# LSTM–GRU residual kernel: start-up work before the first time step, reassigned across engines and DMA queues

A Trainium2 kernel in raw Bass, reviewed for correctness before it was run.

## The reference

~~~python
import numpy as np
import jax
import jax.numpy as jnp
def _softmax(x, axis=-1):
    return jax.nn.softmax(x, axis=axis)
def _gelu(x):
    return jax.nn.gelu(x, approximate=True)
def _silu(x):
    return jax.nn.silu(x)
def _sigmoid(x):
    return jax.nn.sigmoid(x)
def _layernorm(x, axis=-1, eps=1e-05):
    m = jnp.mean(x, axis=axis, keepdims=True)
    v = jnp.var(x, axis=axis, keepdims=True)
    return (x - m) / jnp.sqrt(v + eps)
def _scatter_add(tgt, idx, src, axis=0):
    return tgt.at[idx].add(src)
def _segment_sum(src, seg, n):
    return jax.ops.segment_sum(src, seg, n)
kernel_name = 'mk_cond_resid_d2_seqx_r8_6e0e97'
def setup_inputs(seed: int=0):
    np.random.seed(seed)
    _w = jnp.asarray
    def _rec_inputs():
        import jax
        import jax.numpy as jnp
        _rk = jax.random.key(seed)
        x = -0.000125 + 0.9999 * jax.random.normal(jax.random.fold_in(_rk, 1), (32, 32, 128), jnp.float32)
        _lenS = 32 - jax.random.randint(jax.random.fold_in(_rk, 7), (32,), 0, max(1, 32 // 4) + 1, jnp.int32)
        _lenS2 = 32 - jax.random.randint(jax.random.fold_in(_rk, 8), (32,), 0, max(1, 32 // 4) + 1, jnp.int32)
        cond_1024 = -0.00493535 + 1.00056 * jax.random.normal(jax.random.fold_in(_rk, 11), (32, 128), jnp.float32)
        return (x, cond_1024)
    x, cond_1024 = _rec_inputs()
    def _L0_cond_setup():
        import jax, jax.numpy as jnp
        import numpy as np
        import math
        N, T, D, H = (64, 64, 128, 128)
        key = jax.random.key(seed)
        k1, k2, k3, k4 = jax.random.split(key, 4)
        x = jax.random.normal(k1, (N, T, D), dtype=jnp.float32)
        h0 = jax.random.normal(k2, (N, H), dtype=jnp.float32)
        Wx = jax.random.normal(k3, (D, 4 * H), dtype=jnp.float32) / math.sqrt(D)
        Wh = jax.random.normal(k4, (H, 4 * H), dtype=jnp.float32) / math.sqrt(H)
        b = jnp.zeros((4 * H,), dtype=jnp.float32)
        return {'x': x, 'h0': h0, 'Wx': Wx, 'Wh': Wh, 'b': b}
    _L0_cond_all = _L0_cond_setup()
    _L0_cond_in = {k: v for k, v in _L0_cond_all.items() if k in ('Wx', 'Wh', 'b')}
    del _L0_cond_all
    def _L1_cond_setup():
        import jax, jax.numpy as jnp
        import numpy as np
        B, T, D_IN, V_IN, E = (64, 128, 128, 128, 128)
        key = jax.random.key(seed)
        ks = jax.random.split(key, 16)
        s = 0.01
        return {'video': jax.random.normal(ks[0], (B, V_IN), jnp.float32), 'seq': jax.random.normal(ks[1], (B, T, D_IN), jnp.float32), 'W_z': jax.random.normal(ks[2], (D_IN, E), jnp.float32) * s, 'U_z': jax.random.normal(ks[3], (E, E), jnp.float32) * s, 'C_z': jax.random.normal(ks[4], (V_IN, E), jnp.float32) * s, 'b_z': jnp.zeros((E,), jnp.float32), 'W_r': jax.random.normal(ks[5], (D_IN, E), jnp.float32) * s, 'U_r': jax.random.normal(ks[6], (E, E), jnp.float32) * s, 'C_r': jax.random.normal(ks[7], (V_IN, E), jnp.float32) * s, 'b_r': jnp.zeros((E,), jnp.float32), 'W': jax.random.normal(ks[8], (D_IN, E), jnp.float32) * s, 'U': jax.random.normal(ks[9], (E, E), jnp.float32) * s, 'C': jax.random.normal(ks[10], (V_IN, E), jnp.float32) * s, 'b': jnp.zeros((E,), jnp.float32)}
    _L1_cond_all = _L1_cond_setup()
    _L1_cond_in = {k: v for k, v in _L1_cond_all.items() if k in ('W_z', 'U_z', 'C_z', 'b_z', 'W_r', 'U_r', 'C_r', 'b_r', 'W', 'U', 'C', 'b')}
    del _L1_cond_all
    return {'x': x, 'cond_1024': cond_1024, 'L0_cond_Wx': _L0_cond_in['Wx'], 'L0_cond_Wh': _L0_cond_in['Wh'], 'L0_cond_b': _L0_cond_in['b'], 'L1_cond_W_z': _L1_cond_in['W_z'], 'L1_cond_U_z': _L1_cond_in['U_z'], 'L1_cond_C_z': _L1_cond_in['C_z'], 'L1_cond_b_z': _L1_cond_in['b_z'], 'L1_cond_W_r': _L1_cond_in['W_r'], 'L1_cond_U_r': _L1_cond_in['U_r'], 'L1_cond_C_r': _L1_cond_in['C_r'], 'L1_cond_b_r': _L1_cond_in['b_r'], 'L1_cond_W': _L1_cond_in['W'], 'L1_cond_U': _L1_cond_in['U'], 'L1_cond_C': _L1_cond_in['C'], 'L1_cond_b': _L1_cond_in['b']}
def reference(x, cond_1024, L0_cond_Wx, L0_cond_Wh, L0_cond_b, L1_cond_W_z, L1_cond_U_z, L1_cond_C_z, L1_cond_b_z, L1_cond_W_r, L1_cond_U_r, L1_cond_C_r, L1_cond_b_r, L1_cond_W, L1_cond_U, L1_cond_C, L1_cond_b):
    import jax
    import jax.numpy as jnp
    def _L0_cond_ref(x, h0, Wx, Wh, b):
        import jax, jax.numpy as jnp
        import numpy as np
        import math
        N, T, D, H = (64, 64, 128, 128)
        Hdim = h0.shape[1]
        xW = jnp.einsum('ntd,dg->ntg', x, Wx) + b
        def step(carry, xw_t):
            prev_h, prev_c = carry
            a = xw_t + prev_h @ Wh
            i = jax.nn.sigmoid(a[:, :Hdim])
            f = jax.nn.sigmoid(a[:, Hdim:2 * Hdim])
            o = jax.nn.sigmoid(a[:, 2 * Hdim:3 * Hdim])
            g = jnp.tanh(a[:, 3 * Hdim:])
            next_c = f * prev_c + i * g
            next_h = o * jnp.tanh(next_c)
            return ((next_h, next_c), next_h)
        c0 = jnp.zeros_like(h0)
        _, hs = jax.lax.scan(step, (h0, c0), jnp.swapaxes(xW, 0, 1))
        return jnp.swapaxes(hs, 0, 1)
    def _L1_cond_ref(video, seq, W_z, U_z, C_z, b_z, W_r, U_r, C_r, b_r, W, U, C, b):
        import jax, jax.numpy as jnp
        import numpy as np
        B, T, D_IN, V_IN, E = (64, 128, 128, 128, 128)
        vz = video @ C_z + b_z
        vr = video @ C_r + b_r
        vh = video @ C + b
        xz = jnp.einsum('btd,de->bte', seq, W_z)
        xr = jnp.einsum('btd,de->bte', seq, W_r)
        xh = jnp.einsum('btd,de->bte', seq, W)
        def step(h, xs):
            xzt, xrt, xht = xs
            z = jax.nn.sigmoid(xzt + h @ U_z + vz)
            r = jax.nn.sigmoid(xrt + h @ U_r + vr)
            hh = jnp.tanh(xht + r * h @ U + vh)
            h_new = (1.0 - z) * h + z * hh
            return (h_new, h_new)
        h0 = jnp.zeros((seq.shape[0], U.shape[0]), seq.dtype)
        xs = (jnp.swapaxes(xz, 0, 1), jnp.swapaxes(xr, 0, 1), jnp.swapaxes(xh, 0, 1))
        _, out_t = jax.lax.scan(step, h0, xs)
        return jnp.swapaxes(out_t, 0, 1)
    x = x + _L0_cond_ref(x, cond_1024, L0_cond_Wx, L0_cond_Wh, L0_cond_b)
    x = x + _L1_cond_ref(cond_1024, x, L1_cond_W_z, L1_cond_U_z, L1_cond_C_z, L1_cond_b_z, L1_cond_W_r, L1_cond_U_r, L1_cond_C_r, L1_cond_b_r, L1_cond_W, L1_cond_U, L1_cond_C, L1_cond_b)
    return x
_drawn_inputs = setup_inputs
def setup_inputs(seed=0):
    import zlib
    import numpy as np
    out = dict(_drawn_inputs(seed))
    spreads = {'L0_cond_b': (0.0, 0.1),
     'L1_cond_b_z': (0.0, 2.0),
     'L1_cond_b_r': (0.0, 2.0),
     'L1_cond_b': (0.0, 0.1)}
    factors = {'L1_cond_W_z': 8.0,
     'L1_cond_U_z': 64.0,
     'L1_cond_C_z': 8.0,
     'L1_cond_W_r': 31.05,
     'L1_cond_U_r': 200.0,
     'L1_cond_C_r': 21.71,
     'L1_cond_U': 7.479}
    for name, (base, spread) in spreads.items():
        noise = np.random.default_rng([zlib.crc32(name.encode()), seed]).standard_normal(out[name].shape)
        drawn = base * np.exp(spread * noise) if base else spread * noise
        out[name] = jnp.asarray(drawn.astype(out[name].dtype))
    for name, factor in factors.items():
        out[name] = (out[name] * factor).astype(out[name].dtype)
    return out
~~~

## The kernel before

This version passed the check below.

~~~python
import concourse.bass as bass
from concourse import mybir
from contextlib import ExitStack
F32 = mybir.dt.float32
BF16 = mybir.dt.bfloat16
F16 = mybir.dt.float16
ALU = mybir.AluOpType
ACT = mybir.ActivationFunctionType
def lstm_then_gru_residual(nc, x, cond, Wx, Wh, b, W_z, U_z, C_z, b_z, W_r, U_r, C_r, b_r, W, U, C, b_h, out):
    N, T, D = x.shape
    P = 128
    assert D == P and Wx.shape[1] == 4 * P and T % 4 == 0 and 4 * N == P
    NG = 4
    L = NG * N
    TG = P // N
    Q = T // TG
    NP = T // 2
    LAG = 3
    FILL = 320
    FILL_C = 384
    BUSY = 8
    x_groups = x.rearrange("b (q t) d -> q t b d", t=TG)
    out_groups = out.rearrange("b (q t) d -> q t b d", t=TG)
    ctx = ExitStack()
    with ctx:
        def sb(name, shape, dt=F32):
            return ctx.enter_context(nc.sbuf_tensor(name, shape, dt))
        def bank(name):
            return ctx.enter_context(nc.psum_tensor(name, [P, 512], F32))
        def sem(name):
            return ctx.enter_context(nc.semaphore(name))
        ident = sb("ident", [P, P])
        x_rows = sb("x_rows", [P, Q, D])
        cond_rows = sb("cond_rows", [N, D])
        X2 = sb("X2", [P, T * N])
        condT = sb("condT", [P, N])
        Wx_raw = sb("Wx_raw", [P, NG * P])
        Wh_raw = sb("Wh_raw", [P, NG * P])
        Wx_s = sb("Wx_s", [P, NG * P])
        condT_half = sb("condT_half", [P, N])
        Wh_part = sb("Wh_part", [P, 3, NG * P], BF16)
        Wh_left = sb("Wh_left", [P, 1, NG * P])
        gW_raw = sb("gW_raw", [P, 3, P])
        gU_raw = sb("gU_raw", [P, 3, P])
        gC = sb("gC", [P, 3, P])
        gW = sb("gW", [P, 3, P])
        gU = sb("gU", [P, 3, P])
        gb = sb("gb", [P, 3])
        V_rh = sb("V_rh", [P, 2, 2, N])
        V_z = sb("V_z", [P, 2, N])
        b_cols = sb("b_cols", [P, NG])
        b_wide = sb("b_wide", [P, TG, NG, N])
        gates = sb("gates", [P, 2, 5 * N])
        vu = sb("vu", [P, 2, 2 * N])
        th = sb("th", [P, 2, N])
        H = sb("H", [P, 4 * N])
        H_part = sb("H_part", [P, 2, 2, N], F16)
        X1 = sb("X1", [P, 4 * N])
        G = sb("G", [P, 8 * N])
        tr = sb("tr", [P, 2, N])
        tz = sb("tz", [P, 2, N])
        hh = sb("hh", [P, 2, N])
        RH = sb("RH", [P, 2, N])
        An = sb("An", [P, 2, N])
        Pz = sb("Pz", [P, 2, N])
        y_rows = sb("y_rows", [P, D])
        warm = sb("warm", [P, 1])
        busy = sb("busy", [P, P], BF16)
        lstm_ps = [bank("lstm_ps0"), bank("lstm_ps1")]
        rh_ps = [bank("rh_ps0"), bank("rh_ps1")]
        z_ps = [bank("z_ps0"), bank("z_ps1")]
        xT_ps = [rh_ps[0], z_ps[0], z_ps[1]]
        idle_ps = bank("idle_ps")
        XT_GROUPS = [(0, 1), (1, 4), (4, 8)]
        y_ps = bank("y_ps")
        cond_ps = y_ps
        x0_in = sem("x0_in")
        x_in = sem("x_in")
        cond_in = sem("cond_in")
        wx_in = sem("wx_in")
        wh_in = sem("wh_in")
        b_in = sem("b_in")
        gw_in = sem("gw_in")
        gu_in = sem("gu_in")
        gc_in = sem("gc_in")
        gb_in = sem("gb_in")
        ident_zero = sem("ident_zero")
        ident_ready = sem("ident_ready")
        opened = sem("opened")
        xT_ready = sem("xT_ready")
        condT_ps_ready = sem("condT_ps_ready")
        x2_ready = sem("x2_ready")
        condT_ready = sem("condT_ready")
        wx_ready = sem("wx_ready")
        wh_step = sem("wh_step")
        wh_left_ready = sem("wh_left_ready")
        wh_ready = sem("wh_ready")
        b_ready = sem("b_ready")
        gw_ready = sem("gw_ready")
        gu_ready = sem("gu_ready")
        v_ps_ready = sem("v_ps_ready")
        v_ready = sem("v_ready")
        lstm_seeded = sem("lstm_seeded")
        gru_seeded = sem("gru_seeded")
        warm_zero = sem("warm_zero")
        busy_zero = sem("busy_zero")
        c_ready = sem("c_ready")
        h_hi_ready = sem("h_hi_ready")
        h_ready = sem("h_ready")
        h_lo_ready = sem("h_lo_ready")
        g_ready = sem("g_ready")
        lstm_pre = sem("lstm_pre")
        gates_ready = sem("gates_ready")
        vu_ready = sem("vu_ready")
        th_ready = sem("th_ready")
        r_pre = sem("r_pre")
        z_pre = sem("z_pre")
        r_ready = sem("r_ready")
        z_ready = sem("z_ready")
        rh_ready = sem("rh_ready")
        hh_pre = sem("hh_pre")
        hh_ready = sem("hh_ready")
        pz_ready = sem("pz_ready")
        x1_ready = sem("x1_ready")
        x1_used = sem("x1_used")
        yx_done = sem("yx_done")
        yT_ready = sem("yT_ready")
        y_rows_ready = sem("y_rows_ready")
        out_done = sem("out_done")
        block = ctx.enter_context(nc.Block())
        def r_cols(g):
            return rh_ps[g // 2 % 2][:, g % 2 * 2 * N:g % 2 * 2 * N + N]
        def hh_cols(g):
            return rh_ps[g // 2 % 2][:, g % 2 * 2 * N + N:g % 2 * 2 * N + 2 * N]
        def z_cols(g):
            return z_ps[g // 2 % 2][:, g % 2 * N:g % 2 * N + N]
        def run_slots(slot):
            for t in range(T + LAG):
                slot(t)
        @block.sync
        def _(sp):
            sp.dma_start(x_rows[:, 0, :], x_groups[0]).then_inc(x0_in, 16)
            sp.dma_start(Wh_raw[:, :], Wh).then_inc(wh_in, 16)
            for j in range(TG):
                sp.dma_start(x_rows[j * N:(j + 1) * N, 1:Q, :],
                             x.rearrange("b (q t) d -> t b q d", t=TG)[j, :, 1:Q, :]).then_inc(x_in, 16)
            for j, w in enumerate((C_r, C_z, C)):
                sp.dma_start(gC[:, j, :], w).then_inc(gc_in, 16)
            for j, w in enumerate((b_r, b_z, b_h)):
                sp.dma_start(gb[:, j:j + 1], w.rearrange("(d a) -> d a", a=1)).then_inc(gb_in, 16)
            for j, w in enumerate((W_r, W_z, W)):
                sp.dma_start(gW_raw[:, j, :], w).then_inc(gw_in, 16)
            for j, w in enumerate((U_r, U_z, U)):
                sp.dma_start(gU_raw[:, j, :], w).then_inc(gu_in, 16)
            with sp.Fori(0, Q) as q:
                sp.wait_ge(y_rows_ready, q + 1)
                sp.dma_start(out_groups[bass.ds(q, 1)], y_rows[:, :]).then_inc(out_done, 16)
            sp.wait_ge(out_done, 16 * Q)
        @block.gpsimd
        def _(pool):
            nc.gpsimd.memset(ident[:, :], 0.0).then_inc(ident_zero, 1)
            pool.wait_ge(ident_zero, 1)
            nc.gpsimd.affine_select(out=ident[:, :], in_=ident[:, :], compare_op=ALU.not_equal, fill=1.0,
                                    base=0, pattern=[[-1, P]], channel_multiplier=1).then_inc(ident_ready, 1)
            pool.dma_start(b_cols[:, :], b.rearrange("(g d) -> d g", g=NG), allow_slow_non_contiguous=True).then_inc(b_in, 16)
            def slot(t):
                if t % 2 == 0 and 2 <= t <= T:
                    p = t // 2 - 1
                    pool.wait_ge(h_ready, 2 * p + 2)
                    if p in (0, 2, 8):
                        pool.wait_ge(x2_ready, 1 + (p > 0) + (p > 2))
                    if p >= 2:
                        pool.wait_ge(x1_used, p - 1)
                        pool.wait_ge(yx_done, p // 2)
                    c = 2 * p % 4 * N
                    nc.gpsimd.tensor_tensor(X1[:, c:c + 2 * N], X2[:, p * 2 * N:(p + 1) * 2 * N],
                                            H[:, c:c + 2 * N], ALU.add).then_inc(x1_ready, 1)
            run_slots(slot)
        @block.scalar
        def _(act):
            act.dma_start(Wx_raw[:, :], Wx).then_inc(wx_in, 16)
            act.dma_start(cond_rows[:, :], cond).then_inc(cond_in, 16)
            act.wait_ge(warm_zero, 1)
            nc.scalar.activation(warm[:, :], warm[:, :], ACT.Tanh)
            def seed_lstm(k):
                nc.scalar.copy(lstm_ps[k % 2][:, :], b_wide[:, :, :, :].rearrange("p t g n -> p (t g n)")
                               ).then_inc(lstm_seeded, 1)
            def seed_gru(p):
                nc.scalar.copy(rh_ps[p % 2][:, 0:4 * N], V_rh[:, :, :, :].rearrange("p t g n -> p (t g n)")
                               ).then_inc(gru_seeded, 1)
                nc.scalar.copy(z_ps[p % 2][:, 0:2 * N], V_z[:, :, :].rearrange("p t n -> p (t n)")
                               ).then_inc(gru_seeded, 1)
            act.wait_ge(b_ready, NG)
            act.wait_ge(opened, 2)
            seed_lstm(0)
            act.wait_ge(condT_ps_ready, 1)
            nc.scalar.mul(condT_half[:, :], cond_ps[:, 0:N], 0.5).then_inc(condT_ready, 1)
            nc.scalar.copy(condT[:, :], cond_ps[:, 0:N]).then_inc(condT_ready, 1)
            def x2_copy(i):
                a, e = XT_GROUPS[i]
                act.wait_ge(xT_ready, i + 1)
                nc.scalar.mul(X2[:, a * P:e * P], xT_ps[i][:, 0:(e - a) * P], 2.0).then_inc(x2_ready, 1)
            x2_copy(0)
            def wh_part(k, src, scale_ifo, scale_g):
                nc.scalar.mul(Wh_part[:, k, 0:3 * P], src[:, 0:3 * P], scale_ifo).then_inc(wh_step, 1)
                nc.scalar.mul(Wh_part[:, k, 3 * P:], src[:, 3 * P:], scale_g).then_inc(wh_step, 1)
            act.wait_ge(wh_in, 16)
            wh_part(0, Wh_raw, 0.25, 0.5)
            act.wait_ge(wh_left_ready, 2)
            wh_part(1, Wh_left[:, 0, :], 1.0, 1.0)
            def slot(t):
                g = t - LAG
                if t < T:
                    act.wait_ge(lstm_pre, t + 1)
                    nc.scalar.activation(gates[:, t % 2, 0:L], lstm_ps[t // TG % 2][:, t % TG * L:(t % TG + 1) * L],
                                         ACT.Tanh).then_inc(gates_ready, 1)
                if g >= 0:
                    act.wait_ge(r_pre, g + 1)
                    nc.scalar.activation(tr[:, g % 2, :], r_cols(g), ACT.Tanh).then_inc(r_ready, 1)
                if t < T:
                    act.wait_ge(c_ready, t + 2)
                    nc.scalar.activation(th[:, t % 2, :], gates[:, (t + 1) % 2, L:L + N], ACT.Tanh,
                                         scale=0.5).then_inc(th_ready, 1)
                if g >= 0:
                    act.wait_ge(z_pre, g + 1)
                    nc.scalar.activation(tz[:, g % 2, :], z_cols(g), ACT.Tanh).then_inc(z_ready, 1)
                    act.wait_ge(hh_pre, g + 1)
                    nc.scalar.activation(hh[:, g % 2, :], hh_cols(g), ACT.Tanh).then_inc(hh_ready, 1)
                if t < 2:
                    x2_copy(t + 1)
                if t == 0:
                    seed_lstm(1)
                if t == 1:
                    act.wait_ge(gw_in, 48)
                    nc.scalar.mul(gW[:, 0:2, :], gW_raw[:, 0:2, :], 0.25).then_inc(gw_ready, 1)
                    nc.scalar.mul(gW[:, 2, :], gW_raw[:, 2, :], 0.5).then_inc(gw_ready, 1)
                    act.wait_ge(v_ready, 3)
                    act.wait_ge(opened, 5)
                    seed_gru(0)
                if t == 2:
                    act.wait_ge(opened, 6)
                if t % 2 == 0 and 2 <= t < T:
                    if t >= 4:
                        act.wait_ge(hh_ready, t - 2)
                    seed_gru(t // 2)
                if t % TG == TG - 1 and t // TG + 2 < Q:
                    act.wait_ge(gates_ready, t + 1)
                    seed_lstm(t // TG + 2)
            run_slots(slot)
        @block.vector
        def _(dve):
            nc.vector.memset(busy[:, :], 0.0).then_inc(busy_zero, 1)
            nc.vector.memset(warm[:, :], 0.0).then_inc(warm_zero, 1)
            nc.vector.memset(gates[:, 0, L:L + N], 0.0).then_inc(c_ready, 1)
            nc.vector.memset(G[:, 7 * N:8 * N], 0.0).then_inc(g_ready, 1)
            def lstm_weights(dst, raw, arrived, ready):
                dve.wait_ge(arrived, 16)
                nc.vector.tensor_scalar(dst[:, 0:3 * P], raw[:, 0:3 * P], 0.25, None, ALU.mult).then_inc(ready, 1)
                nc.vector.tensor_scalar(dst[:, 3 * P:], raw[:, 3 * P:], 0.5, None, ALU.mult).then_inc(ready, 1)
            dve.wait_ge(b_in, 16)
            for g in range(NG):
                nc.vector.tensor_scalar(b_wide[:, :, g, :], b_cols[:, g:g + 1].rearrange("p (a b) -> p a b", a=1)
                                        .to_broadcast([P, TG, N]), 0.5 if g < 3 else 1.0, None,
                                        ALU.mult).then_inc(b_ready, 1)
            lstm_weights(Wx_s, Wx_raw, wx_in, wx_ready)
            def wh_split():
                dve.wait_ge(wh_step, 2)
                for c, e, f in ((0, 3 * P, 0.25), (3 * P, 4 * P, 0.5)):
                    nc.vector.scalar_tensor_tensor(out=Wh_left[:, 0, c:e], in0=Wh_raw[:, c:e], scalar=f,
                                                   in1=Wh_part[:, 0, c:e], op0=ALU.mult,
                                                   op1=ALU.subtract).then_inc(wh_left_ready, 1)
                dve.wait_ge(wh_step, 4)
                nc.vector.tensor_tensor(Wh_part[:, 2, :], Wh_left[:, 0, :], Wh_part[:, 1, :],
                                        ALU.subtract).then_inc(wh_ready, 1)
            wh_split()
            def v_setup():
                dve.wait_ge(gb_in, 48)
                dve.wait_ge(v_ps_ready, 1)
                for g, dst in enumerate((V_rh[:, :, 0, :], V_z[:, :, :], V_rh[:, :, 1, :])):
                    nc.vector.tensor_scalar(dst, cond_ps[:, 128 + g * N:128 + (g + 1) * N]
                                            .rearrange("p (a n) -> p a n", a=1).to_broadcast([P, 2, N]),
                                            gb[:, g:g + 1], 0.5 if g < 2 else 1.0,
                                            ALU.add, ALU.mult).then_inc(v_ready, 1)
            def stt(out_, in0, scalar, in1, op0, op1):
                return nc.vector.scalar_tensor_tensor(out=out_, in0=in0, scalar=scalar, in1=in1, op0=op0, op1=op1)
            def slot(t):
                g = t - LAG
                b_, gb_ = t % 2, g % 2
                hc, gc, gp = t % 4 * N, g % 8 * N, (g - 1) % 8 * N
                if t < T:
                    if t == 0:
                        dve.wait_ge(c_ready, 1)
                    dve.wait_ge(gates_ready, t + 1)
                    stt(vu[:, b_, :], gates[:, b_, 0:2 * N], 1.0, gates[:, b_, 3 * N:5 * N],
                        ALU.add, ALU.mult).then_inc(vu_ready, 1)
                if t < T:
                    dve.wait_ge(vu_ready, t + 1)
                    stt(gates[:, 1 - b_, L:L + N], vu[:, b_, N:2 * N], 0.5, vu[:, b_, 0:N],
                        ALU.mult, ALU.add).then_inc(c_ready, 1)
                if g >= 0:
                    dve.wait_ge(r_ready, g + 1)
                    stt(RH[:, gb_, :], tr[:, gb_, :], 1.0, G[:, gp:gp + N], ALU.add, ALU.mult).then_inc(rh_ready, 1)
                if t < T:
                    dve.wait_ge(th_ready, t + 1)
                    stt(H_part[:, b_, 0, :], gates[:, b_, 2 * N:3 * N], 1.0, th[:, b_, :],
                        ALU.add, ALU.mult).then_inc(h_hi_ready, 1)
                    stt(H[:, hc:hc + N], gates[:, b_, 2 * N:3 * N], 1.0, th[:, b_, :],
                        ALU.add, ALU.mult).then_inc(h_ready, 1)
                if g >= 0:
                    dve.wait_ge(z_ready, g + 1)
                    stt(An[:, gb_, :], tz[:, gb_, :], -1.0, G[:, gp:gp + N], ALU.add, ALU.mult)
                if t < T - 1:
                    dve.wait_ge(h_ready, t + 1)
                    nc.vector.tensor_tensor(H_part[:, b_, 1, :], H[:, hc:hc + N], H_part[:, b_, 0, :],
                                            ALU.subtract).then_inc(h_lo_ready, 1)
                if g >= 0:
                    dve.wait_ge(hh_ready, g + 1)
                    stt(Pz[:, gb_, :], tz[:, gb_, :], 1.0, hh[:, gb_, :], ALU.add, ALU.mult).then_inc(pz_ready, 1)
                if g >= 0:
                    dve.wait_ge(pz_ready, g + 1)
                    stt(G[:, gc:gc + N], An[:, gb_, :], -0.5, Pz[:, gb_, :], ALU.mult, ALU.add).then_inc(g_ready, 1)
                if t == 0:
                    v_setup()
                if t == 1:
                    dve.wait_ge(gu_in, 48)
                    nc.vector.tensor_scalar(gU[:, :, :], gU_raw[:, :, :], 0.25, None, ALU.mult).then_inc(gu_ready, 1)
                if t % TG == 3 and t >= 7:
                    y_out(t // TG - 1)
            def y_out(q):
                dve.wait_ge(yT_ready, q + 1)
                if q >= 1:
                    dve.wait_ge(out_done, 16 * q)
                nc.vector.tensor_scalar(y_rows[:, :], y_ps[:, 0:P], 0.5, None, ALU.mult).then_inc(y_rows_ready, 1)
            run_slots(slot)
            y_out(Q - 1)
        @block.tensor
        def _(pe):
            def mm(out_, lhsT, rhs):
                return nc.tensor.matmul(out_, lhsT, rhs, start=False, stop=False, skip_group_check=True)
            def x_transpose(i):
                a, e = XT_GROUPS[i]
                pe.wait_ge(x0_in if i == 0 else x_in, 16 if i == 0 else 16 * TG)
                for q in range(a, e):
                    last = nc.tensor.transpose(xT_ps[i][:, (q - a) * P:(q - a + 1) * P], x_rows[:, q, :], ident[:, :])
                last.then_inc(xT_ready, 1)
            def gate_cols(k, g):
                return lstm_ps[k % 2][:, :].rearrange("p (t w) -> p t w", t=TG)[:, :, g * N:(g + 1) * N]
            def lstm_x(k, g):
                mm(gate_cols(k, g), Wx_s[:, g * P:(g + 1) * P], X2[:, k * P:(k + 1) * P])
            def gru_x(p, j):
                a = 2 * p % 4 * N
                if j == 1:
                    dst = z_ps[p % 2][:, 0:2 * N]
                else:
                    dst = rh_ps[p % 2][:, 0:4 * N].rearrange("p (t w) -> p t w", t=2)[:, :, j // 2 * N:(j // 2 + 1) * N]
                return mm(dst, gW[:, j, :], X1[:, a:a + 2 * N])
            def zeros(bank_, cols=512):
                return nc.tensor.matmul(bank_[:, 0:cols], busy[:, :], busy[:, 0:1].to_broadcast([P, cols]),
                                        start=True, stop=True, skip_group_check=True)
            def keep_busy(n, cols=512):
                for _ in range(n):
                    zeros(idle_ps, cols)
            def open_bank(bank_):
                zeros(bank_).then_inc(opened, 1)
            pe.wait_ge(busy_zero, 1)
            open_bank(lstm_ps[0])
            open_bank(lstm_ps[1])
            keep_busy(BUSY)
            pe.wait_ge(ident_ready, 1)
            pe.wait_ge(cond_in, 16)
            nc.tensor.transpose(cond_ps[:, 0:N], cond_rows[:, :], ident[0:N, 0:N]).then_inc(condT_ps_ready, 1)
            x_transpose(0)
            keep_busy(2)
            pe.wait_ge(wx_ready, 2)
            pe.wait_ge(x2_ready, 1)
            pe.wait_ge(lstm_seeded, 1)
            for g in range(NG):
                lstm_x(0, g)
            pe.wait_ge(condT_ready, 2)
            pe.wait_ge(wh_in, 16)
            def recurrent(t, g, part, hpart):
                return mm(gate_cols(t // TG, g)[:, t % TG, :], Wh_part[:, part, g * P:(g + 1) * P],
                          H_part[:, (t - 1) % 2, hpart, :])
            def slot(t):
                k, s_ = t // TG, t % TG
                g = t - LAG
                if t == 0:
                    for gate in range(NG):
                        last = mm(gate_cols(0, gate)[:, 0, :], Wh_raw[:, gate * P:(gate + 1) * P],
                                  condT[:, :] if gate == 3 else condT_half[:, :])
                    last.then_inc(lstm_pre, 1)
                elif t < T:
                    if t == 1:
                        pe.wait_ge(wh_step, 4)
                        pe.wait_ge(wh_ready, 1)
                    pe.wait_ge(h_hi_ready, t)
                    for gate in range(NG):
                        for part in range(3):
                            recurrent(t, gate, part, 0)
                    pe.wait_ge(h_lo_ready, t)
                    for gate in range(NG):
                        for part in range(2):
                            last = recurrent(t, gate, part, 1)
                    last.then_inc(lstm_pre, 1)
                if t == 0:
                    x_transpose(1)
                    pe.wait_ge(gc_in, 48)
                    for j in range(3):
                        last = nc.tensor.matmul(cond_ps[:, 128 + j * N:128 + (j + 1) * N], gC[:, j, :], condT[:, :],
                                                start=(j == 0), stop=True, skip_group_check=True)
                    last.then_inc(v_ps_ready, 1)
                if t == 1:
                    x_transpose(2)
                if t == 0:
                    keep_busy(2)
                if t == 1:
                    pe.wait_ge(x2_ready, 2)
                    open_bank(rh_ps[0])
                    open_bank(rh_ps[1])
                    open_bank(z_ps[0])
                if t == 2:
                    pe.wait_ge(x2_ready, 3)
                    open_bank(z_ps[1])
                if t % 2 == 0 and 2 <= t <= T:
                    p = t // 2 - 1
                    if p == 0:
                        pe.wait_ge(gw_ready, 2)
                    pe.wait_ge(gru_seeded, 2 * p + 2)
                    pe.wait_ge(x1_ready, p + 1)
                    gru_x(p, 0)
                if s_ == 1 and t > TG:
                    y_x1(k - 1)
                if s_ == 3:
                    if k + 1 < Q:
                        lstm_x(k + 1, 2)
                    elif t < T:
                        keep_busy(1)
                if g >= 0:
                    gp = (g - 1) % 8 * N
                    if g == 0:
                        pe.wait_ge(gu_ready, 1)
                    pe.wait_ge(g_ready, g + 1)
                    mm(r_cols(g), gU[:, 0, :], G[:, gp:gp + N]).then_inc(r_pre, 1)
                    mm(z_cols(g), gU[:, 1, :], G[:, gp:gp + N]).then_inc(z_pre, 1)
                if t % 2 == 0 and 2 <= t <= T:
                    gru_x(p, 1)
                    gru_x(p, 2).then_inc(x1_used, 1)
                if s_ == 1 and k + 1 < Q:
                    pe.wait_ge(lstm_seeded, k + 2)
                    lstm_x(k + 1, 0)
                    lstm_x(k + 1, 1)
                if s_ == 3:
                    if t >= 7:
                        y_g(k - 1)
                    if k + 1 < Q:
                        lstm_x(k + 1, 3)
                if t >= T or k + 1 == Q and s_ % 2 == 1:
                    keep_busy(1)
                if g >= 0:
                    pe.wait_ge(rh_ready, g + 1)
                    mm(hh_cols(g), gU[:, 2, :], RH[:, g % 2, :]).then_inc(hh_pre, 1)
                if t < T - 1:
                    keep_busy(1, FILL)
                if t >= T - 1:
                    keep_busy(2)
            def y_x1(q):
                if q >= 1:
                    pe.wait_ge(y_rows_ready, q)
                nc.tensor.matmul(y_ps[:, 0:P], X1[:, :], ident[:, :], start=True, stop=False,
                                 skip_group_check=True).then_inc(yx_done, 1)
            def y_g(q):
                gc = q % 2 * TG * N
                pe.wait_ge(g_ready, TG * q + TG + 1)
                mm(y_ps[:, 0:P], G[:, gc:gc + TG * N], ident[:, :]).then_inc(yT_ready, 1)
            run_slots(slot)
            y_g(Q - 1)
_INS = ['x', 'cond_1024', 'L0_cond_Wx', 'L0_cond_Wh', 'L0_cond_b',
        'L1_cond_W_z', 'L1_cond_U_z', 'L1_cond_C_z', 'L1_cond_b_z',
        'L1_cond_W_r', 'L1_cond_U_r', 'L1_cond_C_r', 'L1_cond_b_r',
        'L1_cond_W', 'L1_cond_U', 'L1_cond_C', 'L1_cond_b']
def kernel(**inputs):
    import numpy as _np
    import concourse.bacc as _bacc
    from concourse import mybir as _mybir
    from concourse.bass_utils import run_bass_kernel_spmd as _run
    nc = _bacc.Bacc("TRN2", target_bir_lowering=False, num_devices=1)
    arrays, args = {}, []
    for name in _INS:
        a = _np.ascontiguousarray(inputs[name])
        arrays[f"in_{name}_dram"] = a
        args.append(nc.dram_tensor(f"in_{name}_dram", a.shape, _mybir.dt.from_np(a.dtype), kind="ExternalInput").ap())
    args.append(nc.dram_tensor("out_0_dram", inputs["x"].shape, _mybir.dt.float32, kind="ExternalOutput").ap())
    lstm_then_gru_residual(nc, *args)
    r = _run(nc, [arrays], core_ids=[0])
    return r.results[0]["out_0_dram"]
~~~

## The change

The change shortens the path to the first LSTM step. The first group of four steps no longer waits for scaled weights or for the doubled input before its input product. The Vector engine seeds its gate bank straight from the bias columns, and its input product uses the raw `Wx` with `x_half` and `x_first` copied from the transposed input. Wide-bias preparation and half of the third `Wh` part move to GpSimd, several loads change queue, and the all-zero matmul operand shrinks to one broadcast column.

~~~diff
--- before.py
+++ after.py
@@ -17,9 +17,9 @@
     NP = T // 2
     LAG = 3
     FILL = 320
     FILL_C = 384
-    BUSY = 8
+    BUSY = 4
     x_groups = x.rearrange("b (q t) d -> q t b d", t=TG)
     out_groups = out.rearrange("b (q t) d -> q t b d", t=TG)
     ctx = ExitStack()
     with ctx:
@@ -33,8 +33,10 @@
         x_rows = sb("x_rows", [P, Q, D])
         cond_rows = sb("cond_rows", [N, D])
         X2 = sb("X2", [P, T * N])
         condT = sb("condT", [P, N])
+        x_half = sb("x_half", [P, P])
+        x_first = sb("x_first", [P, P])
         Wx_raw = sb("Wx_raw", [P, NG * P])
         Wh_raw = sb("Wh_raw", [P, NG * P])
         Wx_s = sb("Wx_s", [P, NG * P])
         condT_half = sb("condT_half", [P, N])
@@ -64,9 +66,9 @@
         An = sb("An", [P, 2, N])
         Pz = sb("Pz", [P, 2, N])
         y_rows = sb("y_rows", [P, D])
         warm = sb("warm", [P, 1])
-        busy = sb("busy", [P, P], BF16)
+        busy = sb("busy", [P, 1], BF16)
         lstm_ps = [bank("lstm_ps0"), bank("lstm_ps1")]
         rh_ps = [bank("rh_ps0"), bank("rh_ps1")]
         z_ps = [bank("z_ps0"), bank("z_ps1")]
         xT_ps = [rh_ps[0], z_ps[0], z_ps[1]]
@@ -86,8 +88,10 @@
         gb_in = sem("gb_in")
         ident_zero = sem("ident_zero")
         ident_ready = sem("ident_ready")
         opened = sem("opened")
+        x_first_ready = sem("x_first_ready")
+        first_seeded = sem("first_seeded")
         xT_ready = sem("xT_ready")
         condT_ps_ready = sem("condT_ps_ready")
         x2_ready = sem("x2_ready")
         condT_ready = sem("condT_ready")
@@ -127,20 +131,27 @@
         yT_ready = sem("yT_ready")
         y_rows_ready = sem("y_rows_ready")
         out_done = sem("out_done")
         block = ctx.enter_context(nc.Block())
+        def gate_cols(k, g):
+            return lstm_ps[k % 2][:, :].rearrange("p (t w) -> p t w", t=TG)[:, :, g * N:(g + 1) * N]
         def r_cols(g):
             return rh_ps[g // 2 % 2][:, g % 2 * 2 * N:g % 2 * 2 * N + N]
         def hh_cols(g):
             return rh_ps[g // 2 % 2][:, g % 2 * 2 * N + N:g % 2 * 2 * N + 2 * N]
         def z_cols(g):
             return z_ps[g // 2 % 2][:, g % 2 * N:g % 2 * N + N]
+        def b_over_group(g):
+            return b_cols[:, g:g + 1].rearrange("p (a b) -> p a b", a=1).to_broadcast([P, TG, N])
+        def gate_scale(g):
+            return 0.5 if g < 3 else 1.0
         def run_slots(slot):
             for t in range(T + LAG):
                 slot(t)
         @block.sync
         def _(sp):
             sp.dma_start(x_rows[:, 0, :], x_groups[0]).then_inc(x0_in, 16)
+            sp.dma_start(Wx_raw[:, :], Wx).then_inc(wx_in, 16)
             sp.dma_start(Wh_raw[:, :], Wh).then_inc(wh_in, 16)
             for j in range(TG):
                 sp.dma_start(x_rows[j * N:(j + 1) * N, 1:Q, :],
                              x.rearrange("b (q t) d -> t b q d", t=TG)[j, :, 1:Q, :]).then_inc(x_in, 16)
@@ -149,10 +160,8 @@
             for j, w in enumerate((b_r, b_z, b_h)):
                 sp.dma_start(gb[:, j:j + 1], w.rearrange("(d a) -> d a", a=1)).then_inc(gb_in, 16)
             for j, w in enumerate((W_r, W_z, W)):
                 sp.dma_start(gW_raw[:, j, :], w).then_inc(gw_in, 16)
-            for j, w in enumerate((U_r, U_z, U)):
-                sp.dma_start(gU_raw[:, j, :], w).then_inc(gu_in, 16)
             with sp.Fori(0, Q) as q:
                 sp.wait_ge(y_rows_ready, q + 1)
                 sp.dma_start(out_groups[bass.ds(q, 1)], y_rows[:, :]).then_inc(out_done, 16)
             sp.wait_ge(out_done, 16 * Q)
@@ -161,9 +170,17 @@
             nc.gpsimd.memset(ident[:, :], 0.0).then_inc(ident_zero, 1)
             pool.wait_ge(ident_zero, 1)
             nc.gpsimd.affine_select(out=ident[:, :], in_=ident[:, :], compare_op=ALU.not_equal, fill=1.0,
                                     base=0, pattern=[[-1, P]], channel_multiplier=1).then_inc(ident_ready, 1)
-            pool.dma_start(b_cols[:, :], b.rearrange("(g d) -> d g", g=NG), allow_slow_non_contiguous=True).then_inc(b_in, 16)
+            for j, w in enumerate((U_r, U_z, U)):
+                pool.dma_start(gU_raw[:, j, :], w).then_inc(gu_in, 16)
+            pool.wait_ge(b_in, 16)
+            for g in range(NG):
+                nc.gpsimd.tensor_scalar(b_wide[:, :, g, :], b_over_group(g), gate_scale(g), None,
+                                        ALU.mult).then_inc(b_ready, 1)
+            pool.wait_ge(wh_step, 4)
+            nc.gpsimd.tensor_tensor(Wh_part[:, 2, 2 * P:], Wh_left[:, 0, 2 * P:], Wh_part[:, 1, 2 * P:],
+                                    ALU.subtract).then_inc(wh_ready, 1)
             def slot(t):
                 if t % 2 == 0 and 2 <= t <= T:
                     p = t // 2 - 1
                     pool.wait_ge(h_ready, 2 * p + 2)
@@ -177,9 +194,10 @@
                                             H[:, c:c + 2 * N], ALU.add).then_inc(x1_ready, 1)
             run_slots(slot)
         @block.scalar
         def _(act):
-            act.dma_start(Wx_raw[:, :], Wx).then_inc(wx_in, 16)
+            act.dma_start(b_cols[:, :], b.rearrange("(g d) -> d g", g=NG),
+                          allow_slow_non_contiguous=True).then_inc(b_in, 16)
             act.dma_start(cond_rows[:, :], cond).then_inc(cond_in, 16)
             act.wait_ge(warm_zero, 1)
             nc.scalar.activation(warm[:, :], warm[:, :], ACT.Tanh)
             def seed_lstm(k):
@@ -189,11 +207,11 @@
                 nc.scalar.copy(rh_ps[p % 2][:, 0:4 * N], V_rh[:, :, :, :].rearrange("p t g n -> p (t g n)")
                                ).then_inc(gru_seeded, 1)
                 nc.scalar.copy(z_ps[p % 2][:, 0:2 * N], V_z[:, :, :].rearrange("p t n -> p (t n)")
                                ).then_inc(gru_seeded, 1)
-            act.wait_ge(b_ready, NG)
-            act.wait_ge(opened, 2)
-            seed_lstm(0)
+            act.wait_ge(xT_ready, 1)
+            nc.scalar.mul(x_half[:, :], xT_ps[0][:, 0:P], 0.5).then_inc(x_first_ready, 1)
+            nc.scalar.copy(x_first[:, :], xT_ps[0][:, 0:P]).then_inc(x_first_ready, 1)
             act.wait_ge(condT_ps_ready, 1)
             nc.scalar.mul(condT_half[:, :], cond_ps[:, 0:N], 0.5).then_inc(condT_ready, 1)
             nc.scalar.copy(condT[:, :], cond_ps[:, 0:N]).then_inc(condT_ready, 1)
             def x2_copy(i):
@@ -228,8 +246,10 @@
                     nc.scalar.activation(hh[:, g % 2, :], hh_cols(g), ACT.Tanh).then_inc(hh_ready, 1)
                 if t < 2:
                     x2_copy(t + 1)
                 if t == 0:
+                    act.wait_ge(b_ready, NG)
+                    act.wait_ge(opened, 2)
                     seed_lstm(1)
                 if t == 1:
                     act.wait_ge(gw_in, 48)
                     nc.scalar.mul(gW[:, 0:2, :], gW_raw[:, 0:2, :], 0.25).then_inc(gw_ready, 1)
@@ -257,22 +277,19 @@
                 dve.wait_ge(arrived, 16)
                 nc.vector.tensor_scalar(dst[:, 0:3 * P], raw[:, 0:3 * P], 0.25, None, ALU.mult).then_inc(ready, 1)
                 nc.vector.tensor_scalar(dst[:, 3 * P:], raw[:, 3 * P:], 0.5, None, ALU.mult).then_inc(ready, 1)
             dve.wait_ge(b_in, 16)
+            dve.wait_ge(opened, 1)
             for g in range(NG):
-                nc.vector.tensor_scalar(b_wide[:, :, g, :], b_cols[:, g:g + 1].rearrange("p (a b) -> p a b", a=1)
-                                        .to_broadcast([P, TG, N]), 0.5 if g < 3 else 1.0, None,
-                                        ALU.mult).then_inc(b_ready, 1)
+                nc.vector.tensor_scalar(gate_cols(0, g).rearrange("p t n -> p t n"), b_over_group(g), gate_scale(g), None,
+                                        ALU.mult).then_inc(first_seeded, 1)
             lstm_weights(Wx_s, Wx_raw, wx_in, wx_ready)
             def wh_split():
                 dve.wait_ge(wh_step, 2)
                 for c, e, f in ((0, 3 * P, 0.25), (3 * P, 4 * P, 0.5)):
                     nc.vector.scalar_tensor_tensor(out=Wh_left[:, 0, c:e], in0=Wh_raw[:, c:e], scalar=f,
                                                    in1=Wh_part[:, 0, c:e], op0=ALU.mult,
                                                    op1=ALU.subtract).then_inc(wh_left_ready, 1)
-                dve.wait_ge(wh_step, 4)
-                nc.vector.tensor_tensor(Wh_part[:, 2, :], Wh_left[:, 0, :], Wh_part[:, 1, :],
-                                        ALU.subtract).then_inc(wh_ready, 1)
             wh_split()
             def v_setup():
                 dve.wait_ge(gb_in, 48)
                 dve.wait_ge(v_ps_ready, 1)
@@ -299,8 +316,12 @@
                         ALU.mult, ALU.add).then_inc(c_ready, 1)
                 if g >= 0:
                     dve.wait_ge(r_ready, g + 1)
                     stt(RH[:, gb_, :], tr[:, gb_, :], 1.0, G[:, gp:gp + N], ALU.add, ALU.mult).then_inc(rh_ready, 1)
+                if t == 0:
+                    dve.wait_ge(wh_step, 4)
+                    nc.vector.tensor_tensor(Wh_part[:, 2, 0:2 * P], Wh_left[:, 0, 0:2 * P], Wh_part[:, 1, 0:2 * P],
+                                            ALU.subtract).then_inc(wh_ready, 1)
                 if t < T:
                     dve.wait_ge(th_ready, t + 1)
                     stt(H_part[:, b_, 0, :], gates[:, b_, 2 * N:3 * N], 1.0, th[:, b_, :],
                         ALU.add, ALU.mult).then_inc(h_hi_ready, 1)
@@ -342,10 +363,8 @@
                 pe.wait_ge(x0_in if i == 0 else x_in, 16 if i == 0 else 16 * TG)
                 for q in range(a, e):
                     last = nc.tensor.transpose(xT_ps[i][:, (q - a) * P:(q - a + 1) * P], x_rows[:, q, :], ident[:, :])
                 last.then_inc(xT_ready, 1)
-            def gate_cols(k, g):
-                return lstm_ps[k % 2][:, :].rearrange("p (t w) -> p t w", t=TG)[:, :, g * N:(g + 1) * N]
             def lstm_x(k, g):
                 mm(gate_cols(k, g), Wx_s[:, g * P:(g + 1) * P], X2[:, k * P:(k + 1) * P])
             def gru_x(p, j):
                 a = 2 * p % 4 * N
@@ -354,9 +373,9 @@
                 else:
                     dst = rh_ps[p % 2][:, 0:4 * N].rearrange("p (t w) -> p t w", t=2)[:, :, j // 2 * N:(j // 2 + 1) * N]
                 return mm(dst, gW[:, j, :], X1[:, a:a + 2 * N])
             def zeros(bank_, cols=512):
-                return nc.tensor.matmul(bank_[:, 0:cols], busy[:, :], busy[:, 0:1].to_broadcast([P, cols]),
+                return nc.tensor.matmul(bank_[:, 0:cols], busy[:, :].to_broadcast([P, P]), busy[:, :].to_broadcast([P, cols]),
                                         start=True, stop=True, skip_group_check=True)
             def keep_busy(n, cols=512):
                 for _ in range(n):
                     zeros(idle_ps, cols)
@@ -366,17 +385,17 @@
             open_bank(lstm_ps[0])
             open_bank(lstm_ps[1])
             keep_busy(BUSY)
             pe.wait_ge(ident_ready, 1)
+            x_transpose(0)
+            keep_busy(3)
             pe.wait_ge(cond_in, 16)
             nc.tensor.transpose(cond_ps[:, 0:N], cond_rows[:, :], ident[0:N, 0:N]).then_inc(condT_ps_ready, 1)
-            x_transpose(0)
-            keep_busy(2)
-            pe.wait_ge(wx_ready, 2)
-            pe.wait_ge(x2_ready, 1)
-            pe.wait_ge(lstm_seeded, 1)
+            pe.wait_ge(first_seeded, NG)
+            pe.wait_ge(wx_in, 16)
+            pe.wait_ge(x_first_ready, 2)
             for g in range(NG):
-                lstm_x(0, g)
+                mm(gate_cols(0, g), Wx_raw[:, g * P:(g + 1) * P], x_half[:, :] if g < 3 else x_first[:, :])
             pe.wait_ge(condT_ready, 2)
             pe.wait_ge(wh_in, 16)
             def recurrent(t, g, part, hpart):
                 return mm(gate_cols(t // TG, g)[:, t % TG, :], Wh_part[:, part, g * P:(g + 1) * P],
@@ -391,9 +410,9 @@
                     last.then_inc(lstm_pre, 1)
                 elif t < T:
                     if t == 1:
                         pe.wait_ge(wh_step, 4)
-                        pe.wait_ge(wh_ready, 1)
+                        pe.wait_ge(wh_ready, 2)
                     pe.wait_ge(h_hi_ready, t)
                     for gate in range(NG):
                         for part in range(3):
                             recurrent(t, gate, part, 0)
@@ -445,9 +464,12 @@
                 if t % 2 == 0 and 2 <= t <= T:
                     gru_x(p, 1)
                     gru_x(p, 2).then_inc(x1_used, 1)
                 if s_ == 1 and k + 1 < Q:
-                    pe.wait_ge(lstm_seeded, k + 2)
+                    if k == 0:
+                        pe.wait_ge(wx_ready, 2)
+                        pe.wait_ge(x2_ready, 2)
+                    pe.wait_ge(lstm_seeded, k + 1)
                     lstm_x(k + 1, 0)
                     lstm_x(k + 1, 1)
                 if s_ == 3:
                     if t >= 7:
~~~

## The check

The check is the build for the chip, then a run in the instruction-level simulator with its race detector on. The run must end, and the outputs must be finite and agree with the reference within bounds. The ways it can end:

A. it passes
B. a data race: two accesses to the same memory (SBUF, PSUM or DRAM) that nothing orders, a PSUM bank conflict among them
C. a semaphore race: a wait that different increments can meet, or an increment or clear that is not ordered with a wait and can change what the wait sees
D. deadlock or hang: instructions wait on each other for ever, whether the build finds the cycle, the simulator stops, or the run times out
E. NaN or inf turns up in an output or on the way
F. wrong values: finite, but they differ from the reference by more than the check allows
G. a read of memory that was never written or still holds another tile's data, or an access out of bounds
H. the build refuses the kernel: no space, an operand or instruction that the hardware rules do not allow, or a check of the builder such as low-precision accumulation
I. the chip stops the program with an error

## The review, before the run

Sizes: N=32, T=32, TG=4, Q=8, NG=4, LAG=3.

**First gate bank, `lstm_ps[0]` (riskiest).** PE opens it with a `start=True` zero matmul. DVE waits `opened >= 1`. Only PE increments `opened`, in order, and the first increment belongs to `lstm_ps[0]`. DVE writes four disjoint fp32 column sets and raises `first_seeded` to 4. PE waits `pe.wait_ge(first_seeded, NG)` before any accumulating matmul. DVE writes leave the written-bits alone (the Trainium skill, "PSUM — Partial Sum Buffer"). The bits set by the opening matmul therefore make the products add to the seed. While DVE writes, PE touches only `lstm_ps[1]`, `idle_ps`, `rh_ps[0]` and `y_ps`, so no bank is shared.

**Scaling.** The old product was 0.25·Wx·2x for three gates and 0.5·Wx·2x for the fourth. The new one is Wx·0.5x and Wx·x, with bias factors 0.5 and 1.0, so it is equal. `Wx_raw` is guarded by `wx_in` 16, and both copies by `x_first_ready` 2. Columns keep the `t*N+b` order of `X2`.

**`lstm_seeded` recount.** `seed_lstm(0)` is gone, so seed k now brings the count to k. PE waits `k + 1` for group k+1: 1 at t=1, 2 at t=5, up to 7 at t=25. The last seed, at t=23, is seed 7. This matches.

**Waits dropped before slot 0.** `wx_ready` 2 and `x2_ready` 2 now precede the first `lstm_x(1, 0)` at t=1. Groups 1–3 need `x2_ready` 2, and groups 4–7 need 3, which t=2 awaits. `rh_ps[0]` is reopened at t=1 after `x2_ready` 2. ACT's reads for `x_half`, `x_first` and `x2_copy(0)` all come earlier in ACT order.

**`b_wide`.** GpSimd writes it after `b_in` 16 and raises `b_ready` to 4. ACT waits for 4 and for `opened` 2 before `seed_lstm(1)`. No earlier reader remains.

**`Wh_part[:, 2]`.** DVE writes columns 0:256 and GpSimd 256:512, disjoint and together complete. Both wait `wh_step` 4. ACT's third and fourth increments come after its wait on `wh_left_ready` 2, so DVE's `Wh_left` writes are ordered for both readers. `wh_ready` gets exactly two increments and PE waits for 2, so neither alone can satisfy it.

**Deadlock.** PE slot 0 needs DVE's seeds, ACT's copies and loads. DVE's seeds need only `b_in` and the first open, which needs DVE's own earlier memset. ACT's `wh_part(1)` needs `wh_split`, which needs `wh_part(0)`; all of it precedes the slots. DVE's new wait in slot 0 needs `wh_step` 4, which ACT gives before its slot 0. GpSimd blocks on the same count, after `b_wide` is done. There is no cycle.

**Moved DMAs.** `wx_in` 16, `b_in` 16 and `gu_in` 48 are all waited at full count. The cond transpose is still guarded by `cond_in` and `ident_ready`; its bank is rewritten only after `condT_ready` 2.

**Least trusted: the zero operand.** `busy` is now [P, 1] and the stationary side is `busy[:, :].to_broadcast([P, P])`, a step of zero. The moving operand already used this form. The Trainium skill, "TensorE: Matmul & The Clock Gate", gives a fast-weight-load column step range of -1,023 to 1,024, which includes 0. The output still covers 128 partitions, so every quadrant's bits are set. The one element is memset before `busy_zero`.

**Operand rules.** GpSimd touches only SBUF here. Its `tensor_scalar` and mixed fp32/bf16 subtract repeat forms DVE already ran. The PSUM seed is fp32. The identity `rearrange` on `gate_cols(0, g)` changes nothing. The two new SBUF tiles add 1 KiB per partition.

Chances: A 0.90, B 0.03, C 0.01, D 0.01, E 0.005, F 0.01, G 0.005, H 0.025, I 0.005.

Forecast: A

## The result

The version passed the check.

## Which parts matter

Each of these was run through the same check:

- the change without its part at lines 143 to 181 (from `sp.dma_start(Wh_raw[:, :], Wh).then_inc(wh_in, 16)`) of the kernel before: deadlocked ("DeadlockException: Deadlock detected! / simulate(): machine quiescent with 17 timeline(s) still parked — deadlock: /   core 0 I-1204: parked on SemWait { wait: SyncWait { sync_type: semaphore, id: 122, ant_name: Some("wh_ready"), wait_mode: sem_ge_imm, wait_value: Some(2), wait_reg: None }, receive_overhead_ns: 12 }")
- the change without its part at lines 193 to 264 (from `act.wait_ge(b_ready, NG)`) of the kernel before: failed with a data race ("RaceCondition: Single-core race (core 0) / WRITE(b_wide) without proper synchronization with prior op WRITE(b_wide) which is DVE instruction #5, but this WRITE is only synchronized with DVE instructions through #0. / Prior Instruction I-580 : DVE TensorScalarPtr wait:S[b_in]>=16 out=[dt.float32@b_wide_set:[[512, 128], [128, 4], [1, 32]]] in=[dt.float32@b_cols_set:[[4, 128], [0, 4], [0, 32]], 0.5] op0=AluOpType.mult reverse0=False op1=AluOpType.bypass reverse1=False apply_transpose=False is_tensor_scalar_addr=False is_scalar_tensor_tensor=False is_tensor_")
- the change without its part at lines 358 to 449 (from `return nc.tensor.matmul(bank_[:, 0:cols], busy[:, :], busy[:, 0:1].to_`) of the kernel before: was refused by the build ("AssertionError: matmul output partition dimension mismatch: expected 1 (lhsT free dimension), but got 128 /   line 357, in lstm_then_gru_residual: @block.tensor /   line 385, in _: open_bank(lstm_ps[0])")

## Why

Several places carry risk, and a leave-out run bears on each of the first three below. Each leave-out removes a whole range of edits, so it shows that the pieces must travel together. The ordering inside each piece rests on reading the code.

**Split of `Wh_part[:, 2]`.** GpSimd writes columns from `2 * P` up and DVE writes `0:2 * P`. Both wait `wh_step` 4, and each raises `wh_ready` once. PE waits `pe.wait_ge(wh_ready, 2)` in its slot 1, before the recurrent matmuls that use part 2.

The run without lines 143 to 181 has only DVE's half. It deadlocked with a wait on `wh_ready` for 2, and PE is the only engine that waits on that semaphore. In that run nothing raises `b_ready` either, so ACT's `act.wait_ge(b_ready, NG)` could not have been met. The printed text shows only one of the 17 parked timelines.

Leaving PE's wait at 1 would have let either half satisfy it while the other was still being written (not run).

**Ownership of `b_wide`.** DVE used to write it; now GpSimd does, and DVE seeds `lstm_ps[0]` instead. The run without lines 193 to 264 kept DVE's writes beside GpSimd's. The race detector stopped on two unordered writes of `b_wide`. In the full change GpSimd is the only writer, and ACT waits `b_ready` 4 before `seed_lstm(1)`, the first read.

**Zero operand.** `busy` is now `[P, 1]`. With the old `zeros` body the build refused it: the output has 128 partitions and the stationary operand one column. `busy[:, :].to_broadcast([P, P])` restores the 128 columns, so the opening matmul covers every partition.

**First gate bank.** PE opens `lstm_ps[0]` with `start=True`, and that is the first increment of `opened`. DVE waits `dve.wait_ge(opened, 1)`, writes four disjoint column sets and raises `first_seeded` to 4. PE waits `pe.wait_ge(first_seeded, NG)` before it accumulates. The opening matmul left the written-bits set, so the products add to the seed. Without the `opened` wait, the zeros and the seed would be unordered writes to one bank (not run).

**Recount of `lstm_seeded`.** `seed_lstm(0)` is gone, so seeds 1 to 7 bring the count to 7, and PE waits `k + 1` for k = 0 to 6.

The old `k + 2` would ask for 2 in PE slot 1. The second increment is `seed_lstm(2)`, at the end of ACT slot 3. ACT reaches it only after `lstm_pre` 4, which PE raises in its own slot 3. That is a deadlock (not run).

**Scaling.** The first group uses raw `Wx` with 0.5·x for three gates and x for the fourth. The later groups use 0.25·`Wx` and 0.5·`Wx` with 2x. The products agree, and every factor is a power of two. `Wx_s` and `X2` are still built: the products of groups 1 to 7 use both, and GpSimd's `X1` sum reads `X2` for every group. PE awaits `wx_ready` 2 before the first `lstm_x(1, 0)`.

The evidence does not show whether the change is faster, and it does not test each of these waits singly.

## On a chip

The simulator pass leaves open whether a stationary operand read with a step of zero loads correctly on silicon. The TensorE page gives a column step range that includes zero for its fast weight load, but reports no measurement at zero. The written-bits behaviour under the DVE seed rests on chip measurements on the PSUM page, made for `memset`, `tensor_copy`, `activation` and a ScalarE copy; the page lists none for the `tensor_scalar` that writes this seed.

## The review in hindsight

The forecast was right. The deciding steps were the counts: `wh_ready` "gets exactly two increments and PE waits for 2", and `lstm_seeded` from 1 at t=1 to 7 at t=25. The claim that no earlier reader of `b_wide` remains was also needed, and it is correct.

The leave-out runs fit the same reading. Removing one writer starved `wh_ready`, keeping the old writer raced on `b_wide`, and the old `zeros` body failed on the narrow `busy`. The review named that last operand as least trusted, and its broadcast form was accepted.

One argument was weaker than its conclusion. GpSimd's `tensor_scalar` and mixed fp32/bf16 subtract were called safe because they "repeat forms DVE already ran". Another engine's success does not show that GpSimd accepts a form. The pass settles it for this build and simulator; the argument by itself did not.

## What to carry to other kernels

When work moves from one engine to another, check that the old writer is gone, that the new one writes before the first reader, and that every wait counts the new number of increments. The runs here gave a data race when both writers stayed and a deadlock when one of two counted writers was missing. When a stream of seeds loses its first member, recount every later wait by trip. When an operand tile shrinks, check each use of it: a matmul's output partitions come from the stationary operand's free size.
